# A change to a kernel

A Trainium2 kernel in raw Bass. Each change is traced through the code before it is run; then its result is given, and at the end why.

## The inputs

From the reference program:

~~~python
kernel_name = 'mk_adj_ffn_d2_adj_r2_6a599c'
~~~

The reference program's inputs, by name, type and shape:

~~~text
x: float32 [128, 128, 128]
adj: int32 [128, 128, 128]
L0_gnn_W: float32 [128, 128]
L0_gnn_a_1: float32 [128, 1]
L0_gnn_a_2: float32 [128, 1]
L0_gnn_a_12: float32 [128, 128]
L0_gnn_W_1: float32 [128, 128]
L0_gnn_W_2: float32 [128, 128]
L0_ffn_gate_w: float32 [128, 8]
L0_ffn_gate_b: float32 [8]
L0_ffn_w1: float32 [8, 128, 512]
L0_ffn_b1: float32 [8, 512]
L0_ffn_w2: float32 [8, 512, 128]
L0_ffn_b2: float32 [8, 128]
L1_gnn_W: float32 [128, 128]
L1_gnn_a: float32 [2, 128]
L1_gnn_bias: float32 [128]
L1_ffn_W_gat: float32 [128, 16]
L1_ffn_att_src: float32 [4, 4]
L1_ffn_att_dst: float32 [4, 4]
L1_ffn_b_gat: float32 [16]
L1_ffn_ln_gamma: float32 [16]
L1_ffn_ln_beta: float32 [16]
L1_ffn_W1: float32 [4, 128, 256]
L1_ffn_b1: float32 [4, 256]
L1_ffn_W2: float32 [4, 256, 128]
L1_ffn_b2: float32 [4, 128]
L1_ffn_edge_index: int32 [2, 524288]
~~~

## The kernel

This version passes the check below. Parts that the changes do not touch are left out, as marked.

~~~python
import math
from contextlib import ExitStack
import concourse.bass as bass
from concourse import mybir
ALU = mybir.AluOpType
ACT = mybir.ActivationFunctionType
F32 = mybir.dt.float32
BF16 = mybir.dt.bfloat16
I32 = mybir.dt.int32
U32 = mybir.dt.uint32
AX_X = mybir.AxisListType.X
P = 128
GRAPHS = NODES = FEAT = 128
PER = 4
GROUPS = GRAPHS // PER
# ... lines 16 to 18 left out
TOKENS = GRAPHS * NODES
# ... lines 20 to 23 left out
SLOT_GROUPS = CAPACITY // WIDE
EDGES = 524288
COLS = EDGES // P
LOG_COLS = COLS.bit_length() - 1
LOG_EDGES = EDGES.bit_length() - 1
NODE_BIT = TOKENS
LOG_NODES = TOKENS.bit_length() - 1
KEY_INSIDE = 1 << 28
# ... lines 32 to 38 stand in the diff
ROW = GAT + HEADS
TAB = ROW + HEADS
WINDOW = 24
PART_TILES = 16
PART = PART_TILES * P
BLOCK = 2 * PART
BLOCKS_MAX = EDGES // BLOCK + 1
UNIT = 4
UNITS = GRAPHS // UNIT
# ... lines 48 to 50 left out
SLOT = FEAT + 2
# ... lines 52 to 56 left out
def ge(engine, semaphore, value):
    if isinstance(value, int) and value <= 0:
        return
    engine.wait_ge(semaphore, value)
def across(ap, n):
    return bass.AP(ap.tensor, 0, [[0, P], [1, n]])
def pipeline(engine, first, step, total=GROUPS, after=0):
    for n in range(first, 4):
        step(n, n % 4)
    with engine.Fori(1, total // 4 - 1) as turn:
# ... lines 67 to 72 left out
def normalise(act, out, x, rstd, shift, g):
    for u in range(PER):
        b = g * PER + u
        last = act.activation(out[:, u, :], x[:, bass.ds(b, 1), :].rearrange("p o f -> p (o f)"), ACT.Identity,
                              bias=shift[:, bass.ds(b, 1)], scale=rstd[:, bass.ds(b, 1)])
    return last
def bn(dve, stats, x, g):
    for v in range(PER):
        q = g * PER + v
        last = dve.bn_stats(stats[:, bass.ds(q, 1), :].rearrange("p o s -> p (o s)"), x[:, bass.ds(q, 1), :].rearrange("p o f -> p (o f)"))
    return last
class Norm:
    def __init__(self, sem, tag, stats, scratch, rstd, shift):
        self.made, self.rooted, self.done = (sem(f"norm_{n}_{tag}") for n in ("step", "root", "done"))
        self.stats, self.scratch, self.rstd, self.shift = stats, scratch, rstd, shift
    def dve_before_root(self, dve):
        s, t = self.scratch, self.stats
        even, odd = t[:, :, 1], t[:, :, 4]
        dve.tensor_tensor(s[:, 0, :], even, odd, ALU.subtract).then_inc(self.made, 1)
# ... lines 92 to 109 left out
class Attention:
    def __init__(self, sem, layer, x, masked, stats, rstd, shift, ident, w, view, small, banks, masked_s, key_made):
        def s(name):
            return sem(f"g{layer}_{name}")
        self.first = layer == 0
        self.x, self.masked, self.stats, self.rstd, self.shift, self.ident, self.w = x, masked, stats, rstd, shift, ident, w
# ... lines 116 to 133 left out
    def act(self, act):
        def step(n, u):
# ... lines 136 to 158 left out
            if live(b):
                act.wait_ge(self.below_s, b + 1)
                ge(act, self.probs_turned, b - 1)
                for v in range(PER):
                    last = act.activation(self.probs[:, (u + 2) % 2, v, :], self.score[:, (u + 2) % 2, v, :], ACT.Exp,
                                          bias=self.below[:, (u + 2) % 2, v:v + 1])
                last.then_inc(self.exped, 1)
# ... lines 166 to 173 left out
    def pe(self, pe):
        w = self.w
        def step(n, u):
            b, a = n + 2, n + 3
            if live(n):
                pe.wait_ge(self.exped, n + 1)
                ge(pe, self.probsT_s, n)
                for v in range(PER):
                    last = pe.transpose(self.b_probsT[:, v, :], self.probs[:, u % 2, v, :], self.ident)
                last.then_inc(self.probs_turned, 1)
            if live(b):
# ... lines 185 to 194 left out
                for v in range(PER):
                    if self.first:
                        pe.matmul(self.b_score[:, v, :], self.queries[:, (u + 2) % 2, v, :], f[:, v, :], start=False, stop=False)
                    last = pe.matmul(self.b_score[:, v, :], f[:, v, :], w["query_side"], start=False, stop=(v == PER - 1))
                last.then_inc(self.scored, 1)
            if live(a):
                pe.wait_ge(self.normed, a + 1)
                ge(pe, self.featT_s, a)
                for v in range(PER):
                    last = pe.transpose(self.b_featT[:, v, :], self.feat[:, (u + 3) % 2, v, :], self.ident)
                last.then_inc(self.turned, 1)
            if live(n):
# ... lines 207 to 209 left out
                for v in range(PER):
                    pe.matmul(self.b_sum[:, 0, v:v + 1], self.probsT[:, v, :], w["ones"], start=True, stop=True)
                    last = pe.matmul(self.b_near[:, v, :], self.probsT[:, v, :], self.right[:, u, v, 0, :], start=True, stop=True)
                last.then_inc(self.out_s, 1)
            if live(a):
# ... lines 215 to 220 left out
                for v in range(PER):
                    last = pe.matmul(self.b_right[:, v, :, :], f[:, v, :], w["other"], start=True, stop=True)
                last.then_inc(self.righted, 1)
        pipeline(pe, -3, step)
    def dve_held(self, dve, m):
# ... lines 226 to 230 left out
        for v in range(PER):
            if self.first:
                last = dve.scalar_tensor_tensor(self.out[:, v, :], self.b_near[:, v, :], self.share[:, v:v + 1], self.right[:, m % 4, v, 1, :],
                                                ALU.mult, ALU.add)
            else:
                q = self.x[:, m * PER + v, :]
                last = dve.scalar_tensor_tensor(q, self.b_near[:, v, :], self.share[:, v:v + 1], q, ALU.mult, ALU.add)
        last.then_inc(self.held if self.first else self.updated, 1)
    def dve_scores(self, dve, b):
# ... lines 240 to 245 left out
        dve.tensor_reduce(self.below[:, b % 2, :], self.score[:, b % 2, :, :], AX_X, ALU.max, negate=True).then_inc(self.below_s, 1)
    def dve_biased(self, dve, a):
# ... lines 248 to 251 left out
        dve.tensor_tensor(self.right[:, a % 4, :, 0, :], self.b_right[:, :, 0, :],
                          self.w["bias"].unsqueeze(1).to_broadcast([P, PER, FEAT]), ALU.add).then_inc(self.right_s, 1)
    def dve_updated(self, dve, m):
        if not live(m):
            return
        mine = self.x[:, m * PER:(m + 1) * PER, :]
        if self.first:
# ... lines 259 to 261 left out
            dve.tensor_tensor(mine, mine, self.out[:, :, :], ALU.add).then_inc(self.updated, 1)
        dve.wait_ge(self.updated, m + 1)
        bn(dve, self.stats, self.x, m).then_inc(self.stats_s, 1)
class Projection:
    def __init__(self, sem, tag, x, rstd, shift, ident, weight, cols, into, view, banks):
# ... lines 267 to 269 left out
        self.normed, self.turned, self.featT_s, self.projected, self.kept = (
            sem(f"{tag}_{n}") for n in ("normed", "turned", "featT", "projected", "kept"))
        self.x, self.rstd, self.shift, self.ident, self.weight, self.cols, self.into = x, rstd, shift, ident, weight, cols, into
# ... lines 273 to 283 left out
    def pe(self, pe):
        def step(n, u):
            a = n + 1
            if live(a):
                pe.wait_ge(self.normed, a + 1)
                ge(pe, self.featT_s, a - 1)
                for v in range(PER):
                    last = pe.transpose(self.b_featT[:, (u + 1) % 2, v, :], self.feat[:, (u + 1) % 2, v, :], self.ident)
                last.then_inc(self.turned, 1)
            if live(n):
                pe.wait_ge(self.featT_s, n + 1)
                ge(pe, self.kept, n - 1)
                for v in range(PER):
                    last = pe.matmul(self.b_out[:, u % 2, v, 0:self.cols], self.featT[:, u % 2, v, :], self.weight, start=True, stop=True)
                last.then_inc(self.projected, 1)
        pipeline(pe, -1, step)
    def dve(self, dve, n):
        dve.wait_ge(self.projected, n + 1)
        dve.tensor_scalar(self.into[:, n * PER:(n + 1) * PER, :], self.b_out[:, n % 2, :, 0:self.cols], 1.0, None, ALU.mult).then_inc(self.kept, 1)
def front(nc, sem, a, x, stats, scratch, rstd, shift, masked, tab, W, fills, ident, ones, upto, row_id, wanted, counted, found,
          keys_dram, slots_dram, rows_dram, edges_dram, ids_dram):
    with ExitStack() as ctx:
        def sb(name, shape, dt=F32):
            return ctx.enter_context(nc.sbuf_tensor(name, shape, dt))
# ... lines 308 to 312 left out
        row_ids, counts, coarse = sb("row_ids", [P, SEARCHES], U32), sb("counts", [P, SEARCHES]), sb("coarse", [P, FAN])
# ... lines 314 to 320 left out
        banks = ctx.enter_context(nc.psum_tensor("banks", [P, 8, 512], F32))
# ... lines 322 to 325 left out
        edges_in, x_in, gate_in, gat_in, gat_made, key_made = (sem(n) for n in ("edges_in", "x_in", "gate_in", "gat_in", "gat_made", "key_made"))
        zeroed, slots_clear, cleared, masked_s = (sem(n) for n in ("zeroed", "slots_clear", "cleared", "masked"))
        adj_in = [sem(f"adj_in{c}") for c in range(ADJ_SLOTS)]
        made, half_ready, turned, copied, sorted_s, keys_out, ids_s, ids_out = (
            sem(f"sort_{n}") for n in ("step", "half_ready", "turned", "copied", "sorted", "keys_out", "ids", "ids_out"))
        norms = [Norm(sem, tag, stats, scratch, rstd, shift) for tag in ("gnn0", "x0", "gnn1", "gat")]
        first_stats = sem("first_stats")
        att0 = Attention(sem, 0, x, masked, stats, rstd, shift, ident,
                         {"bilinear": W["bilinear"][:, :], "key_side": W["key_col"][:, :], "query_side": W["query_row0"][:, :],
                          "other": W["both0"][:, :], "fill": fills[:, 0, :], "ones": ones[:, 0:1]}, view, att_small, banks, masked_s, key_made)
        att1 = Attention(sem, 1, x, masked, stats, rstd, shift, ident,
                         {"key_side": W["key_row1"][:, :], "query_side": W["query_row1"][:, :],
                          "bias": W["bias1"][:, :], "other": W["other1"][:, :], "fill": fills[:, 1, :], "ones": ones[:, 0:1]},
                         view, att_small, banks, masked_s, key_made)
        logits = view(2048, GRAPHS, EXPERTS)
        gate = Projection(sem, "gate", x, rstd, shift, ident, gate_w[:, :], EXPERTS, logits, view, banks)
        gat = Projection(sem, "gat", x, rstd, shift, ident, gat_w[:, :], TAB, tab, view, banks)
        grown, chosen, tot, scan, work = (view(lo, GRAPHS, EXPERTS) for lo in (3072, 4096, 5120, 6144, 7168))
        best, prob, pos, base, kept = (view(8192 + k * GRAPHS, GRAPHS) for k in range(5))
        order = view(8832, 2, EXPERTS)
        order_i = view(8848, 2, EXPERTS).bitcast(I32)
        incl, total = (banks[:, k:k + 2, :].rearrange("p b (n e) -> p (b n) e", e=EXPERTS) for k in (4, 2))
        route, exped, ranked, ordered, routed = (sem(f"route_{n}") for n in ("step", "exp", "ranked", "order", "done"))
        sent_feat = view(8944, 2, PER, SLOT)
        sent_normed, sent = sem("sent_normed"), (sem("sent_even"), sem("sent_odd"))
        STEPS = EXPERTS * SLOT_GROUPS
        w1, w2 = view(9984, 2, HIDDEN), view(11008, 2, HC, FEAT)
        RING = 5
        rows = [view(7168 + k * PER * SLOT, PER, SLOT) for k in range(RING)]
        rowsT, hid, res = view(1024, 2, WIDE), view(2048, 2, HC, WIDE), view(6144, 2, PER, FEAT)
        b_rowsT = banks[:, 0, :].rearrange("p (r i) -> p r i", r=PER)
        b_hid, b_res = banks[:, 1:4, :], banks[:, 4:6, :].rearrange("p u (r i) -> p u r i", r=PER)
        w_in, res_out = ((sem(f"x0_{n}_even"), sem(f"x0_{n}_odd")) for n in ("w", "out"))
        rows_in = [sem(f"x0_rows{k}") for k in range(RING)]
        rows_turned, rowsT_s, hid_mm, hid_s, res_mm, res_s = (sem(f"x0_{n}") for n in ("turned", "rowsT", "hid_mm", "hid", "res_mm", "res"))
        slots_v = slots_dram.rearrange("(k p r) d -> k p r d", p=P, r=PER)
        tokens_v = rows_dram.rearrange("(b i) d -> i b d", i=NODES)
# ... lines 363 to 369 stand in the diff
                names = "abcd"[:len(shape)]
                return free[:, lo:lo + math.prod(shape)].rearrange(f"p ({' '.join(names)}) -> p {' '.join(names)}", **dict(zip(names, shape)))
            hot_node = free[:, 0:BATCH * P].bitcast(BF16).rearrange("p (u c j) -> p u c j", u=2, c=BATCH)
            hot_graph = free[:, BATCH * P:3 * BATCH * P].bitcast(BF16).rearrange("p (u c j) -> p u c j", u=2, c=BATCH)
            lo = 3 * BATCH * P
            return (hot_node, hot_graph, part_of(lo, 3 * P), part_of(lo + 3 * P, 3 * P).bitcast(I32), part_of(lo + 6 * P, 2, FAN),
                    part_of(lo + 7 * P, 2, FAN).bitcast(I32))
        held, whole, below = (adjacent[:, c, 0:2 * P].bitcast(F32) for c in range(3))
# ... lines 378 to 385 stand in the diff
        BACK_AFTER = {1: 0, 2: 5, 3: 11, 4: 18, 5: 26, 6: 33}
        FIRST_THERE, FIRST_BACK = 20, 22
        ROW_STEPS = 1 + 2 * ((LOG_COLS - 1) // 2) + 1
        from_to = {}
        block = ctx.enter_context(nc.Block())
        REPEAT = 16
        def clears(table):
            return -(-(math.prod(table.shape) // P) // (CLEAR * REPEAT))
        def clear(sp, table, done):
            flat = table.rearrange("(p r) d -> p (r d)", p=P)
            width = math.gcd(flat.shape[1], CLEAR)
            for c in range(clears(table)):
                part = flat[:, c * CLEAR * REPEAT:min((c + 1) * CLEAR * REPEAT, flat.shape[1])].rearrange("p (r w) -> p r w", w=width)
                sp.dma_start(part, zeros[:, 0:width].unsqueeze(1).to_broadcast(list(part.shape))).then_inc(done, 16)
        @block.vector
        def _(dve):
# ... lines 402 to 407 left out
            def link(ins):
                step(ins)
                join()
# ... lines 411 to 425 left out
            def sort():
# ... lines 427 to 435 left out
                for k in range(LOG_COLS, LOG_EDGES + 1):
                    if k > LOG_COLS:
                        for h in (0, 1):
                            cols = slice(h * HALF, (h + 1) * HALF)
# ... lines 440 to 445 left out
                            dve.sem_inc(half_ready, 1)
# ... lines 447 to 453 left out
                    for h in (0, 1):
                        cols = slice(h * HALF, (h + 1) * HALF)
# ... lines 456 to 466 left out
                        if k < LOG_EDGES:
                            dve.sem_inc(half_ready, 1)
# ... lines 469 to 495 left out
            dve.tensor_tensor(att_part[:, :, :], att[:, :, :], gat_w[:, 0:GAT].unsqueeze(1).to_broadcast([P, 2, GAT]), ALU.mult).then_inc(gat_made, 1)
            dve.wait_ge(gat_made, 1)
            dve.tensor_reduce(gat_w[:, GAT:TAB], att_part[:, :, :].rearrange("p a (h e) -> p (a h) e", h=HEADS), AX_X, ALU.add).then_inc(gat_made, 1)
# ... lines 499 to 560 left out
            dve.sem_inc(routed, 1)
            def combine(n):
                dve.wait_ge(came[n % 2], 16 * (n // 2 + 1))
                mine = x[:, n * PER:(n + 1) * PER, :]
                dve.tensor_tensor(mine, mine, got[:, n % 2, :, :], ALU.add).then_inc(added, 1)
# ... lines 566 to 570 left out
            dve.sem_inc(sorted_s, 1)
            table, tiles = from_to["sorted"]
            hot_node, hot_graph, span, span_i, part, part_i = rank_views()
            tiles_u = tiles[:, :].bitcast(U32)
            link(dve.tensor_copy(coarse[:, :], table[:, 0:COLS:FAN]))
            link(dve.tensor_scalar(part_i[:, 0, :], coarse[:, :].bitcast(I32), LOG_NODES, NODES - 1, ALU.logical_shift_right, ALU.bitwise_and))
            link(dve.tensor_scalar(part_i[:, 1, :], coarse[:, :].bitcast(I32), LOG_NODES + 7, None, ALU.logical_shift_right))
# ... lines 578 to 580 left out
            for c in range(FAN // BATCH):
                ge(dve, counted_s, c - 1)
                cols = slice(c * BATCH, (c + 1) * BATCH)
                dve.tensor_tensor(hot_node[:, c % 2, :, :], span[:, 0:P].unsqueeze(1).to_broadcast([P, BATCH, P]),
                                  part[:, 0, cols].unsqueeze(2).to_broadcast([P, BATCH, P]), ALU.is_equal).then_inc(hot, 1)
                dve.tensor_tensor(hot_graph[:, c % 2, :, :], span[:, P:3 * P].unsqueeze(1).to_broadcast([P, BATCH, 2 * P]),
                                  part[:, 1, cols].unsqueeze(2).to_broadcast([P, BATCH, 2 * P]), ALU.is_equal).then_inc(hot, 1)
# ... lines 588 to 590 left out
            dve.wait_ge(counted_s, FAN // BATCH)
            dve.tensor_copy(held[:, :], b_held).then_inc(rank, 1)
            dve.wait_ge(summed, 2)
            rows_f = found[:, 1, :]
            link(dve.tensor_copy(whole[:, :], b_whole))
            link(dve.tensor_tensor_scan(below[:, :], ones[:, 0:1].to_broadcast([P, 2 * P]), whole[:, :], 0.0, ALU.mult, ALU.add))
            link(dve.tensor_tensor(below[:, :], below[:, :], whole[:, :], ALU.subtract))
# ... lines 598 to 605 stand in the diff
            dve.wait_ge(got_stats, GROUPS)
            norms[2].dve_before_root(dve)
            norms[2].dve_behind_root(dve)
            searched = [0]
# ... lines 610 to 622 stand in the diff
                att1.dve_biased(dve, n + 3)
                att1.dve_updated(dve, n - 1)
                if n == -2:
                    link(dve.tensor_scalar(tiles_u, table[:, :].bitcast(U32), NODE_BIT - 1, None, ALU.bitwise_and))
                    dve.sem_inc(ids_s, 1)
                if n == 0:
                    link(dve.tensor_scalar(bits[:, 6:7], row_id, 0, KEY_DROPPED, ALU.bitwise_and, ALU.bitwise_or))
# ... lines 630 to 647 stand in the diff
            sp.dma_start(pong[:, :].bitcast(I32), a["edges"][1, :].rearrange("(p f) -> p f", p=P)).then_inc(edges_in, 16)
            sp.dma_start(gat_w[:, 0:GAT], a["gat_w"]).then_inc(gat_in, 16)
            sp.dma_start(att[:, :, :], bass.AP(a["att"].tensor, 0, [[0, P], [1, 2 * GAT]]).rearrange("p (a c) -> p a c", a=2)).then_inc(gat_in, 16)
            sp.dma_start(x[:, :, :], a["x"]).then_inc(x_in, 16)
            sp.dma_start(gate_w[:, :], a["gate_w"]).then_inc(gate_in, 16)
            sp.dma_start(gate_b[:, :], across(a["gate_b"], EXPERTS)).then_inc(gate_in, 16)
            for c in range(GROUPS):
                ge(sp, masked_s, c - ADJ_SLOTS + 1)
                sp.dma_start(adjacent[:, c % ADJ_SLOTS, :], a["adj"][:, c * WIDE:(c + 1) * WIDE]).then_inc(adj_in[c % ADJ_SLOTS], 16)
            sp.wait_ge(zeroed, 1)
            clear(sp, slots_dram, slots_clear)
            clear(sp, rows_dram, unwritten)
            clear(sp, edges_dram, cleared)
            ids_tail = ids_dram[P:, :].rearrange("r (p f) -> (r p) f", f=4 * PART_TILES)
            sp.dma_start(ids_tail, zeros[:, 0:4 * PART_TILES].bitcast(U32)).then_inc(cleared, 16)
            for s in sent:
                sp.wait_ge(s, 8 * PER * GROUPS)
            for n in range(STEPS):
                ge(sp, res_s, n - RING + 1)
# ... lines 667 to 669 left out
            for n in range(GROUPS):
                ge(sp, added, n - 1)
                sp.dma_start(got[:, n % 2, :, :], tokens_v[:, n * PER:(n + 1) * PER, :]).then_inc(came[n % 2], 16)
                if n == 1:
                    sp.wait_ge(sorted_s, 1)
                    sp.dma_start(keys_dram.rearrange("(p b) f -> p (b f)", p=P), from_to["sorted"][0][:, :]).then_inc(keys_out, 16)
            sp.wait_ge(ids_s, 1)
            sp.dma_start(ids_dram[0:P, :], from_to["sorted"][1][:, :].bitcast(U32)).then_inc(ids_out, 16)
# ... lines 678 to 680 left out
        def _(pe):
            def there_or_back(n):
                pe.wait_ge(half_ready, n + 1)
                for k in range(4):
                    ge(pe, copied, 4 * n + k - 1)
                    for v in range(PER):
                        blk = n % 2 * BLOCKS // 2 + k * PER + v
                        last = pe.transpose(banks[:, 6 + k % 2, v * P:(v + 1) * P], from_to[n][0][:, blk * P:(blk + 1) * P], ident)
                    last.then_inc(turned, 1)
# ... lines 690 to 697 left out
            for lhs, to in ((upto, incl), (ones, total)):
                for h in (0, 1):
                    cols = slice(h * part_g, (h + 1) * part_g)
                    pe.matmul(to[:, cols, :], lhs[:, :], chosen[:, cols, :], start=True, stop=True).then_inc(ranked, 1)
            turns(0, 0)
            turns(0, 1)
            def turn_rows(m):
                pe.wait_ge(rows_in[m % RING], 16 * (m // RING + 1))
                ge(pe, rowsT_s, m)
                for r in range(PER):
                    last = pe.transpose(b_rowsT[:, r, :], rows[m % RING][:, r, 0:FEAT], ident)
                last.then_inc(rows_turned, 1)
# ... lines 710 to 717 left out
            def results(n):
# ... lines 719 to 722 left out
                for r in range(PER):
                    for c in range(HC):
                        last = pe.matmul(b_res[:, n % 2, r, :], hid[:, n % 2, c, r * P:(r + 1) * P], w2[:, e % 2, c, :], start=False,
                                         stop=(r == PER - 1 and c == HC - 1))
                last.then_inc(res_mm, 1)
# ... lines 728 to 742 left out
            hot_node, hot_graph = rank_views()[0:2]
            for c in range(FAN):
                pe.wait_ge(hot, c // BATCH * 2 + 2)
                last = pe.matmul(b_held, hot_node[:, c // BATCH % 2, c % BATCH, :], hot_graph[:, c // BATCH % 2, c % BATCH, :],
                                 start=(c == 0), stop=(c == FAN - 1))
                if c % BATCH == BATCH - 1:
                    last.then_inc(counted_s, 1)
# ... lines 750 to 759 stand in the diff
                for k in range(4):
                    at = n % 2 * HALF + k * 512
                    act.wait_ge(turned, 4 * n + k + 1)
                    act.activation(from_to[n][1][:, at:at + 512], banks[:, 6 + k % 2, :], ACT.Copy).then_inc(copied, 1)
            def turns(level, half):
                for h in (0, 1):
                    there_or_back(4 * level + 2 * half + h)
# ... lines 767 to 785 left out
            def copy_rows(m):
# ... lines 787 to 791 left out
                act.activation(token_of[:, m % 4, :].unsqueeze(2), rows[m % RING][:, :, FEAT:FEAT + 1], ACT.Copy, bias=float(NO_TOKEN), scale=-1.0).then_inc(token_s, 1)
# ... lines 793 to 800 left out
            def result(n):
# ... lines 802 to 804 left out
                for r in range(PER):
                    last = act.activation(res[:, n % 2, r, :], b_res[:, n % 2, r, :], ACT.Copy, scale=rows[n % RING][:, r, FEAT + 1:SLOT])
                last.then_inc(res_s, 1)
# ... lines 808 to 822 left out
            act.wait_ge(ranked_s, 1)
# ... lines 824 to 828 left out
        def _(pool):
# ... lines 830 to 835 left out
            pool.iota(order_i[:, 0, :], [[-1, EXPERTS]], base=EXPERTS, channel_multiplier=0).then_inc(ordered, 1)
            pool.iota(order_i[:, 1, :], [[CAPACITY, EXPERTS]], base=0, channel_multiplier=0).then_inc(ordered, 1)
            pool.iota(mark_i[:, :], [[-NODES, GRAPHS]], base=NO_TOKEN, channel_multiplier=-1).then_inc(ordered, 1)
            def load(e):
# ... lines 840 to 842 left out
                pool.dma_start(b2[:, h, :], bass.AP(a["b2"].tensor, e * FEAT, [[0, 1], [1, FEAT]])).then_inc(w_in[h], 16)
# ... lines 844 to 847 left out
            for n in range(GROUPS):
                pool.wait_ge(sent_normed, n + 1)
                for v in range(PER):
                    q = n * PER + v
                    pool.indirect_dma_start(slots_dram, bass.IndirectOffsetOnAxis(send[:, q:q + 1], 0), sent_feat[:, n % 2, v, :], None,
                                            bounds_check=EXPERTS * CAPACITY - 1, oob_is_err=False).then_inc(sent[n % 2], 16)
            pool.wait_ge(unwritten, clears(rows_dram) * 16)
            for n in range(STEPS):
                pool.wait_ge(res_s, n + 1)
                pool.wait_ge(token_s, n + 1)
                for r in range(PER):
                    pool.indirect_dma_start(rows_dram, bass.IndirectOffsetOnAxis(token_of[:, n % 4, r:r + 1], 0), res[:, n % 2, r, :], None,
                                            bounds_check=TOKENS - 1, oob_is_err=False).then_inc(res_out[n % 2], 16)
                if (n + 1) % SLOT_GROUPS == 0 and n // SLOT_GROUPS + 2 < EXPERTS:
                    load(n // SLOT_GROUPS + 2)
            pool.wait_ge(sorted_s, 1)
# ... lines 864 to 876 stand in the diff
    ROOT_GUESS = float(0x5F3759DF)
    with ExitStack() as ctx:
        def sb(name, shape, dt=F32):
            return ctx.enter_context(nc.sbuf_tensor(name, shape, dt))
        def ps(name, shape):
            return ctx.enter_context(nc.psum_tensor(name, shape, F32))
        beside, corner, column_end = sb("beside", [P, P]), sb("corner", [P, P]), sb("column_end", [P, P])
        degree, left, clamped = sb("degree", [P, GRAPHS]), sb("left", [P, GRAPHS + UNIT]), sb("clamped", [P, GRAPHS])
        most, flag, loops = sb("most", [P, 1]), sb("flag", [P, 4]), sb("loops", [P, 4], I32)
        unit_i, unit_f, turn_f = sb("unit_i", [P, UNITS], I32), sb("unit_f", [P, UNITS]), sb("turn_f", [P, 4])
        need_i, need, due = sb("need_i", [P, UNITS], I32), sb("need", [P, UNITS]), sb("due", [P, UNITS])
        reached, through, plan_f = sb("reached", [P, UNITS]), sb("through", [P, 4]), sb("plan_f", [P, 4])
        plan = sb("plan", [P, 2, TURNS], I32)
        first_edge = found[:, 0, 0:GRAPHS]
        last_node = sb("last_node", [P, TAB])
        ids, rows = sb("edge_ids", [P, 2, PART_TILES], U32), sb("edge_rows", [P, 2, PART_TILES, ROW])
        win, win_ids = sb("win", [P, UNIT, WINDOW * ROW]), sb("win_ids", [P, UNIT], U32)
        top, total, acc = sb("top", [P, GRAPHS, HEADS]), sb("total", [P, GRAPHS, HEADS]), sb("acc", [P, GRAPHS, GAT])
        self_w, clamp_w, wide = sb("self_w", [P, GRAPHS, HEADS]), sb("clamp_w", [P, GRAPHS, HEADS]), sb("wide", [P, GRAPHS, GAT])
        order_i, order = sb("window_order_i", [P, WINDOW], I32), sb("window_order", [P, WINDOW])
# ... lines 897 to 903 left out
        first, second, w_first, w_second = (sb(n, [P, UNIT]) for n in ("first_best", "second_best", "first_w", "second_w"))
# ... lines 905 to 911 left out
        tabled, consts_in, weights_in, drawn = (sem(f"p_{n}") for n in ("tabled", "consts_in", "weights_in", "drawn"))
        prepared, shifted, spread, turned_plan, planned, init_exp = (sem(f"p_{n}") for n in (
            "prepared", "shifted", "spread", "turned_plan", "planned", "init_exp"))
        ids_in, rows_in, rows_out = ([sem(f"e_{n}{u}") for u in (0, 1)] for n in ("ids_in", "rows_in", "rows_out"))
        picked, win_in, win_late, win_clear, win_seen, win_free = (sem(f"w_{n}") for n in (
            "picked", "in", "late", "clear", "seen", "free"))
        step_s, scored, exped, gap_s, gap_exped = (sem(f"w_{n}") for n in ("step", "scored", "exped", "gap", "gap_exped"))
        normed, turned, featT_s, hid_mm, hid_s, hid_free, res_mm, res_free, summed, out_done = (sem(f"x1_{n}") for n in (
# ... lines 920 to 932 left out
        def take(engine, semaphore, count):
            engine.wait_ge(semaphore, count)
            engine.sem_inc(semaphore, -count)
        marks = {}
        @block.vector
        def _(dve):
            made = [0]
            def link(ins, mark=None):
                ins.then_inc(prepared, 1)
                made[0] += 1
                dve.wait_ge(prepared, made[0])
                marks[mark] = made[0]
            link(dve.memset(due[:, :], 0.0))
            dve.memset(left[:, GRAPHS:GRAPHS + UNIT], 0.0).then_inc(prepared, 1)
            dve.memset(y[:, :, :], 0.0).then_inc(summed, 1)
# ... lines 948 to 952 left out
            dve.wait_ge(drawn, 7)
# ... lines 954 to 980 left out
            dve.wait_ge(spread, 1)
# ... lines 982 to 992 left out
            dve.tensor_copy(win_ids[:, :], first_edge[:, 0:UNIT]).then_inc(picked, 1)
            link(dve.tensor_copy(left[:, 0:GRAPHS], degree[:, :]))
            dve.sem_inc(planned, 1)
# ... lines 996 to 1035 left out
            def turn(came, unit, theirs, after):
                mine, theirs, after = bass.ds(unit * UNIT, UNIT), bass.ds(theirs * UNIT, UNIT), bass.ds(after * UNIT, UNIT)
# ... lines 1038 to 1047 left out
                dve.tensor_tensor(feat[:, :, :], feat[:, :, :], shift[:, mine].unsqueeze(2).to_broadcast([P, UNIT, FEAT]), ALU.add).then_inc(normed, 1)
                came()
                dve.sem_inc(win_seen, 1)
# ... lines 1051 to 1064 left out
                dve.tensor_copy(win_ids[:, :], first_edge[:, after]).then_inc(picked, 1)
# ... lines 1066 to 1069 left out
                dve.tensor_scalar(top[:, mine, :], newtop[:, :, :], 1.0, None, ALU.mult).then_inc(scored, 1)
# ... lines 1071 to 1083 left out
                dve.sem_inc(win_free, 1)
# ... lines 1085 to 1109 left out
                for best, hot in ((first, one), (second, two)):
                    then(dve.tensor_reduce(best[:, :], s4[:, :, :], AX_X, ALU.max))
                    if hot is two:
                        dve.tensor_tensor(w_second[:, :], second[:, :], first[:, :], ALU.subtract).then_inc(gap_s, 1)
# ... lines 1114 to 1128 left out
                dve.sem_inc(hid_free, 1)
                step(dve.tensor_tensor(weighed[:, :, :, :], b_res[:, :, :, :], b2[:, :, :].unsqueeze(2).to_broadcast([P, E, UNIT, FEAT]), ALU.add))
                settle()
                dve.sem_inc(res_free, 1)
# ... lines 1133 to 1137 left out
                dve.tensor_tensor(y[:, :, :], weighed[:, 0, :, :], x[:, mine, :], ALU.add).then_inc(summed, 1)
                take(dve, step_s, done[0])
            dve.sem_inc(win_free, 1)
# ... lines 1141 to 1150 left out
        def _(pool):
            pool.affine_select(out=column_end[:, :], in_=ones[:, :], compare_op=ALU.is_ge, fill=0.0, base=-(P - 1),
                               pattern=[[1, P]], channel_multiplier=0).then_inc(drawn, 1)
            pool.memset(beside[:, :], 0.0).then_inc(drawn, 1)
            pool.wait_ge(drawn, 2)
            pool.affine_select(out=beside[:, :], in_=beside[:, :], compare_op=ALU.not_equal, fill=1.0, base=-1,
                               pattern=[[-1, P]], channel_multiplier=1).then_inc(drawn, 1)
            pool.affine_select(out=corner[:, :], in_=column_end[:, :], compare_op=ALU.is_ge, fill=0.0, base=0,
                               pattern=[[0, P]], channel_multiplier=-1).then_inc(drawn, 1)
            pool.iota(unit_i[:, :], [[1, UNITS]], base=0, channel_multiplier=0).then_inc(drawn, 1)
            pool.iota(order_i[:, :], [[1, WINDOW]], base=0, channel_multiplier=0).then_inc(drawn, 1)
            pool.iota(pref_i[:, :], [[-1, E]], base=E, channel_multiplier=0).then_inc(drawn, 1)
            def gather(u):
                take(pool, ids_in[u], 16)
                for c in range(PART_TILES):
                    pool.indirect_dma_start(rows[:, u, c, :], None, table_dram,
                                            bass.IndirectOffsetOnAxis(ids[:, u, c:c + 1], 0)).then_inc(rows_in[u], 16)
            def windows(landed):
                take(pool, picked, 1)
                for v in range(UNIT):
                    pool.indirect_dma_start(win[:, v, :], None, edges_dram,
                                            bass.IndirectOffsetOnAxis(win_ids[:, v:v + 1], 0)).then_inc(landed, 16)
# ... lines 1173 to 1187 left out
            pool.sem_inc(win_clear, 1)
            with pool.Fori(0, late):
                windows(win_late)
                take(pool, win_free, 1)
                pool.inc_swdge_sem([win_late], [16 * UNIT], mode="sub")
                pool.sem_inc(win_clear, 1)
        @block.sync
        def _(sp):
            for u in (0, 1):
                sp.dma_start(ids[:, u, :], ids_v[u]).then_inc(ids_in[u], 16)
            sp.dma_start(table_dram.rearrange("(b i) c -> i b c", i=NODES), node[:, :, :]).then_inc(tabled, 16)
            sp.wait_ge(tabled, 16)
            sp.dma_start(last_node[:, :], bass.AP(table_dram.tensor, (TOKENS - 1) * TAB, [[0, P], [1, TAB]])).then_inc(consts_in, 16)
            for to, of in ((gat_b, "gat_b"), (gamma, "gamma"), (beta, "beta")):
                sp.dma_start(to[:, :], across(a[of], GAT)).then_inc(consts_in, 16)
            def pass_on(part, u, turn, windows_read):
                sp.wait_ge(rows_in[u], turn * (16 * PART_TILES))
                sp.dma_start(ids[:, u, :], ids_v[bass.ds(part + 2, 1)].rearrange("o q c -> q (o c)")).then_inc(ids_in[u], 16)
                if windows_read:
                    take(sp, win_seen, 1)
                sp.dma_start(edges_v[bass.ds(part, 1)].rearrange("o q f -> q (o f)"), rows[:, u, :, :].rearrange("p c w -> p (c w)")).then_inc(rows_out[u], 16)
# ... lines 1209 to 1218 left out
        def _(act):
# ... lines 1220 to 1226 left out
            def send(unit):
                take(act, summed, 1)
                act.dma_start(out[:, bass.ds(unit * UNIT, UNIT), :], y[:, :, :]).then_inc(out_done, 16)
            def turn(before):
# ... lines 1231 to 1236 left out
                act.sem_inc(hid_mm, -E * HC1)
# ... lines 1238 to 1252 left out
        def _(pe):
            pe.sem_inc(hid_free, 1)
            pe.sem_inc(res_free, 1)
            pe.wait_ge(drawn, 4)
            pe.matmul(b_next[:, 0:2 * GRAPHS], beside[:, :], found[:, 0, 0:2 * GRAPHS], start=True, stop=False)
            pe.matmul(b_next[:, 0:2 * GRAPHS - 1], corner[:, :], found[:, 0, 1:2 * GRAPHS], start=False, stop=False)
            pe.matmul(b_next[:, 2 * GRAPHS - 1:2 * GRAPHS], column_end[:, :], counted, start=False, stop=True).then_inc(shifted, 1)
            pe.wait_ge(prepared, marks["most"])
            pe.transpose(b_most, most[:, :].to_broadcast([P, P]), ident).then_inc(shifted, 1)
            pe.wait_ge(prepared, marks["due"])
            pe.matmul(b_due, ones[:, :], due[:, :], start=True, stop=True).then_inc(spread, 1)
            pe.wait_ge(prepared, marks["plan"])
            for c in range(4):
                last = pe.transpose(b_plan[:, c, :], plan_f[:, c:c + 1].to_broadcast([P, P]), ident)
            last.then_inc(turned_plan, 1)
            pe.wait_ge(weights_in, 64)
            def turn():
                take(pe, normed, 1)
                for v in range(UNIT):
                    last = pe.transpose(b_featT[:, v, :], feat[:, v, :], ident)
                last.then_inc(turned, 1)
# ... lines 1274 to 1280 left out
                for e in range(E):
                    for v in range(UNIT):
                        for c in range(HC1):
                            last = pe.matmul(b_res[:, e, v, :], hid[:, e * HC1 + c, v * P:(v + 1) * P], w2[:, e * HC1 + c, :], start=(c == 0), stop=(c == HC1 - 1))
                last.then_inc(res_mm, 1)
# ... lines 1286 to 1291 left out
def build(nc, a, out):
    keys_dram = nc.dram_tensor("keys", (EDGES // FAN, FAN), F32).ap()
# ... lines 1294 to 1298 left out
    with ExitStack() as top:
        in_use = []
        def sem(name):
            in_use.append(nc.alloc_semaphore(name))
            return in_use[-1]
# ... lines 1304 to 1308 left out
        def keep(name, shape, dt=F32):
            return top.enter_context(nc.sbuf_tensor(name, shape, dt))
# ... lines 1311 to 1315 left out
        ident = keep("ident", [P, P])
        ones = keep("ones", [P, P])
        upto = keep("upto", [P, P])
        row_id = keep("row_id", [P, 1], I32)
        wanted = keep("wanted", [P, SEARCHES])
        counted = keep("counted", [P, 1])
        found = keep("found", [P, 2, SEARCHES])
# ... lines 1323 to 1325 left out
        with ExitStack() as ctx:
            def sb(name, shape, dt=F32):
                return ctx.enter_context(nc.sbuf_tensor(name, shape, dt))
# ... lines 1329 to 1332 left out
            loaded, drawn, prod, made, keyed = sem("loaded"), sem("drawn"), sem("setup_product"), sem("setup_step"), sem("setup_keyed")
            block = ctx.enter_context(nc.Block())
            @block.sync
            def _(sp):
                for to, of in ((w0T, a["gnn0_wT"]), (a12, a["gnn0_a12"]), (cols0, a["gnn0_a"]), (w1, a["gnn1_w"]), (cols1, a["gnn1_aT"]),
                               (W["both0"][:, 0:P], a["gnn0_w2"]), (W["both0"][:, P:2 * P], a["gnn0_w1"]), (W["other1"], a["gnn1_wT"]), (W["bias1"], across(a["gnn1_bias"], P))):
                    sp.dma_start(to[:, :], of).then_inc(loaded, 16)
            @block.gpsimd
            def _(pool):
                pool.memset(ident[:, :], 0.0).then_inc(drawn, 1)
# ... lines 1343 to 1350 stand in the diff
                pool.affine_select(out=upto[:, :], in_=ones[:, :], compare_op=ALU.is_ge, fill=0.0, base=0,
                                   pattern=[[1, P]], channel_multiplier=-1).then_inc(drawn, 1)
                pool.wait_ge(drawn, 7)
            @block.tensor
            def _(pe):
                pe.wait_ge(loaded, 144)
                pe.matmul(ps[:, 0, 0:P], a12[:, :], w0T[:, :], start=True, stop=True).then_inc(prod, 1)
                pe.matmul(ps[:, 0, 128:130], w0T[:, :], cols0[:, :], start=True, stop=True).then_inc(prod, 1)
                pe.matmul(ps[:, 0, 130:132], w1[:, :], cols1[:, :], start=True, stop=True).then_inc(prod, 1)
                pe.wait_ge(made, 1)
                pe.matmul(ps[:, 1, 0:P], m1[:, :], w0T[:, :], start=True, stop=True).then_inc(prod, 1)
            @block.vector
# ... lines 1363 to 1369 stand in the diff
                dve.tensor_copy(m1[:, :], ps[:, 0, 0:P]).then_inc(made, 1)
                dve.tensor_copy(vec[:, :], ps[:, 0, 128:132]).then_inc(made, 1)
                dve.wait_ge(made, 2)
                dve.tensor_copy(W["key_col"][:, :], vec[:, 0:1])
                dve.tensor_copy(W["query_row0"][:, :], vec[:, 1:2].to_broadcast([P, P]))
                dve.tensor_copy(W["query_row1"][:, :], vec[:, 2:3].to_broadcast([P, P]))
                dve.tensor_copy(W["key_row1"][:, :], vec[:, 3:4].to_broadcast([P, P]))
                dve.wait_ge(drawn, 6)
                for layer, fill in enumerate((-9e15, -1e12)):
                    dve.tensor_scalar(fills[:, layer, :], ident[:, :], fill / SLOPE, None, ALU.mult)
                dve.wait_ge(prod, 4)
                dve.tensor_copy(W["bilinear"][:, :], ps[:, 1, 0:P])
        masked = keep("masked", [P, GRAPHS, NODES], BF16)
        tab = masked[:, :, :].rearrange("p b j -> p (b j)").bitcast(F32)[:, 0:GRAPHS * TAB].rearrange("p (n c) -> p n c", c=TAB)
        front(nc, sem, a, x, stats, scratch, rstd, shift, masked, tab, W, fills, ident[:, :], ones, upto, row_id[:, :], wanted, counted[:, :], found,
              keys_dram, slots_dram, rows_dram, edges_dram, ids_dram)
        renew_semaphores()
        edges_and_experts1(nc, sem, a, x, rstd, shift, tab, found, counted[:, :], ids_dram, row_id[:, :], table_dram, edges_dram, out, ident[:, :], ones)
_OUTS = [((GRAPHS, NODES, FEAT), "float32")]
# ... lines 1389 to 1435 left out
~~~

## The check

Each version is built for the chip and then run in the instruction-level simulator with its race detector on. The run must end, and the outputs must be finite and agree with the reference within bounds. A version can fail by a data race, a semaphore race, a deadlock, NaN or inf, wrong values, a read of memory that it has not written, or a refusal by the build. The simulator fills memory that was never written with NaN and refuses most reads of bytes that still belong to an earlier tile.

## Change 1, to the kernel above

~~~diff
--- before.py
+++ after.py
@@ -32,7 +32,9 @@
 KEY_CLAMPED = 2 << 28
 KEY_DROPPED = 3 << 28
 FAN = 64
+FOUR = 4
 SEARCHES = 2 * NODES
+FETCHES = SEARCHES // FOUR
 HEADS = 4
 TOP_EXPERTS = 4
 GAT = HEADS * TOP_EXPERTS
@@ -363,7 +365,7 @@
         token_s, marked, unwritten = sem("x0_token"), sem("marked"), sem("unwritten")
         got = view(0, 2, PER, FEAT)
         came, added, got_stats = (sem("got_even"), sem("got_odd")), sem("got_added"), sem("got_stats")
-        BATCH, SEARCH = 8, 8
+        BATCH, SEARCH = 8, 4
         def rank_views():
             free = from_to["sorted"][1]
             def part_of(lo, *shape):
@@ -378,8 +380,15 @@
         b_held, b_upto, b_whole = (banks[:, k, 0:2 * P] for k in (0, 1, 2))
         span_s, rank, hot, counted_s, summed, ranked_s = (sem(f"rank_{n}") for n in ("span", "step", "hot", "counted", "summed", "done"))
         flat_adj = adjacent[:, :, :].rearrange("p c f -> p (c f)").bitcast(F32)
-        fetched = flat_adj[:, 0:2 * SEARCH * FAN].rearrange("p (u c f) -> p u c f", u=2, c=SEARCH)
-        before = flat_adj[:, 2 * SEARCH * FAN:3 * SEARCH * FAN].rearrange("p (c f) -> p c f", c=SEARCH)
+        fetched = flat_adj[:, 0:4 * SEARCH * FAN].rearrange("p (u c f) -> p u c f", u=2, c=SEARCH)
+        before = flat_adj[:, 4 * SEARCH * FAN:8 * SEARCH * FAN].rearrange("p (c v f) -> p c v f", c=SEARCH // 2, v=FOUR)
+        pick, trips, far = sb("pick", [P, 1], U32), sb("trips", [P, 1], I32), sb("far", [P, 2])
+        b_rank, b_far, b_first = banks[:, 3, 0:SEARCHES], banks[:, 4, 0:1], banks[:, 6, 0:SEARCHES]
+        far_s, spread_s, trips_s, first_s, backed = (sem(f"search_{n}") for n in ("far", "spread", "trips", "first", "backed"))
+        pick_s, pair_in, pair_seen, pair_clear, pair_step = (sem(f"pair_{n}") for n in ("picked", "in", "seen", "clear", "step"))
+        def take(engine, semaphore, count):
+            engine.wait_ge(semaphore, count)
+            engine.sem_inc(semaphore, -count)
         fetched_s, compared, looked = (sem("fetched_even"), sem("fetched_odd")), sem("compared"), sem("looked")
         HALF, LEVELS, BLOCKS = COLS // 2, LOG_EDGES - LOG_COLS, COLS // P
         THERE_AFTER = {1: -1, 2: 4, 3: 10, 4: 17, 5: 24, 6: 31}
@@ -598,8 +607,23 @@
             link(dve.tensor_tensor(below[:, :], below[:, :], held[:, :], ALU.subtract))
             link(dve.tensor_tensor(below[:, :], below[:, :], b_upto, ALU.add))
             link(dve.tensor_scalar(rows_f, below[:, :], -1.0, 0.0, ALU.add, ALU.max))
-            link(dve.tensor_copy(row_ids[:, :], rows_f))
+            dve.sem_inc(rank, 1)
+            dve.wait_ge(summed, 3)
+            link(dve.tensor_copy(rows_f.rearrange("p (v c j) -> p c j v", v=FOUR, c=2), b_rank.rearrange("p (c j v) -> p c j v", c=2, v=FOUR)))
+            lead = coarse
+            link(dve.tensor_scalar(lead[:, :], rows_f[:, 0:FETCHES], float(EDGES // FAN - 2), None, ALU.min))
+            link(dve.tensor_copy(row_ids[:, 0:FETCHES], lead[:, :]))
             dve.sem_inc(ranked_s, 1)
+            link(dve.tensor_copy(row_ids[:, FETCHES:], rows_f[:, FETCHES:]))
+            link(dve.tensor_tensor(counts[:, FETCHES:].rearrange("p (v q) -> p v q", v=FOUR - 1), rows_f[:, FETCHES:].rearrange("p (v q) -> p v q", v=FOUR - 1),
+                                   lead[:, :].unsqueeze(1).to_broadcast([P, FOUR - 1, FETCHES]), ALU.subtract))
+            link(dve.tensor_reduce(far[:, 0:1], counts[:, FETCHES:], AX_X, ALU.max))
+            dve.tensor_scalar(far[:, 0:1], far[:, 0:1], 1.0, None, ALU.is_gt).then_inc(far_s, 1)
+            dve.wait_ge(spread_s, 1)
+            link(dve.tensor_scalar(far[:, 1:2], b_far, 1.0, float(SEARCHES - FETCHES - 1), ALU.min, ALU.mult))
+            link(dve.tensor_scalar(far[:, 1:2], far[:, 1:2], 1.0, None, ALU.add))
+            link(dve.tensor_copy(trips[:, :], far[:, 1:2]))
+            dve.sem_inc(trips_s, 1)
             while joined < GROUPS:
                 combine(joined)
                 joined += 1
@@ -610,13 +634,36 @@
             def search():
                 n = searched[0]
                 searched[0] += 1
-                cols = slice(n * SEARCH, (n + 1) * SEARCH)
                 dve.wait_ge(fetched_s[n % 2], 16 * SEARCH * (n // 2 + 1))
-                dve.tensor_tensor(before[:, :, :], fetched[:, n % 2, :, :],
-                                  wanted[:, cols].unsqueeze(2).to_broadcast([P, SEARCH, FAN]), ALU.is_lt).then_inc(compared, 1)
-                dve.wait_ge(compared, n + 1)
-                dve.tensor_reduce(counts[:, cols], before[:, :, :], AX_X, ALU.add).then_inc(looked, 1)
-                dve.wait_ge(looked, n + 1)
+                for h in (0, 1):
+                    lo = n * SEARCH + h * SEARCH // 2
+                    blocks = slice(lo, lo + SEARCH // 2)
+                    ge(dve, looked, 2 * n + h)
+                    dve.tensor_tensor(before[:, :, :, :], fetched[:, n % 2, h * SEARCH // 2:(h + 1) * SEARCH // 2, :].unsqueeze(2).to_broadcast([P, SEARCH // 2, FOUR, 2 * FAN]),
+                                      wanted[:, :].rearrange("p (v q) -> p q v", v=FOUR)[:, blocks, :].unsqueeze(3).to_broadcast([P, SEARCH // 2, FOUR, 2 * FAN]),
+                                      ALU.is_lt).then_inc(compared, 1)
+                    dve.wait_ge(compared, 2 * n + h + 1)
+                    dve.tensor_reduce(counts[:, :].rearrange("p (v q) -> p q v", v=FOUR)[:, blocks, :], before[:, :, :, :], AX_X, ALU.add).then_inc(looked, 1)
+            def searched_all():
+                dve.wait_ge(looked, 2 * FETCHES // SEARCH)
+                by_four = counts[:, :].rearrange("p (v q) -> p v q", v=FOUR)
+                link(dve.scalar_tensor_tensor(by_four, lead[:, :].unsqueeze(1).to_broadcast([P, FOUR, FETCHES]), float(FAN), by_four, ALU.mult, ALU.add))
+                pair, less = fetched[:, 0, 0, 0:FAN], before[:, 0, 0, 0:FAN]
+                with dve.Fori(0, dve.value_load(trips[0:1, 0:1], min_val=1, max_val=SEARCHES - FETCHES)) as m:
+                    mine = bass.ds(m + FETCHES, 1)
+                    take(dve, pair_clear, 1)
+                    dve.tensor_copy(pick[:, :], row_ids[:, mine]).then_inc(pick_s, 1)
+                    dve.wait_ge(pair_in, 16)
+                    dve.tensor_tensor(less, pair, wanted[:, mine].to_broadcast([P, FAN]), ALU.is_lt).then_inc(pair_step, 1)
+                    dve.wait_ge(pair_step, 1)
+                    dve.tensor_reduce(far[:, 0:1], less, AX_X, ALU.add).then_inc(pair_step, 1)
+                    dve.wait_ge(pair_step, 2)
+                    dve.scalar_tensor_tensor(counts[:, mine], rows_f[:, mine], float(FAN), far[:, 0:1], ALU.mult, ALU.add).then_inc(pair_step, 1)
+                    dve.wait_ge(pair_step, 3)
+                    dve.sem_inc(pair_step, -3)
+                    dve.sem_inc(pair_seen, 1)
+                link(dve.tensor_copy(rows_f.rearrange("p (c j v) -> p c j v", c=2, v=FOUR), counts[:, :].rearrange("p (v c j) -> p c j v", v=FOUR, c=2)))
+                dve.sem_inc(first_s, 1)
             for n in range(-3, GROUPS + 1):
                 att1.dve_held(dve, n - 1)
                 att1.dve_scores(dve, n + 2)
@@ -630,18 +677,17 @@
                     dve.wait_ge(ids_out, 16)
                     link(dve.tensor_scalar(tiles[:, :], table[:, :], bits[:, 6:7].bitcast(F32), None, ALU.is_lt))
                     link(dve.tensor_reduce(counted, tiles[:, :], AX_X, ALU.add))
-                if n >= 0 and n % 4 != 3:
+                if n >= 0 and n % 4 != 3 and searched[0] < FETCHES // SEARCH:
                     search()
+                if n == 26:
+                    searched_all()
             dve.wait_ge(att1.stats_s, GROUPS)
             norms[3].dve_before_root(dve)
             norms[3].dve_behind_root(dve)
             for n in range(GROUPS):
                 gat.dve(dve, n)
-                if n % 4 == 3 and searched[0] < SEARCHES // SEARCH:
-                    search()
-            while searched[0] < SEARCHES // SEARCH:
-                search()
-            dve.scalar_tensor_tensor(found[:, 0, :], rows_f, float(FAN), counts[:, :], ALU.mult, ALU.add)
+            dve.wait_ge(backed, 1)
+            dve.tensor_copy(found[:, 0, :], b_first)
         @block.sync
         def _(sp):
             sp.dma_start(ping[:, :].bitcast(I32), a["edges"][0, :].rearrange("(p f) -> p f", p=P)).then_inc(edges_in, 16)
@@ -750,10 +796,19 @@
             pe.wait_ge(rank, 1)
             pe.matmul(b_upto, upto[:, :], held[:, :], start=True, stop=True).then_inc(summed, 1)
             pe.matmul(b_whole, ones[:, :], held[:, :], start=True, stop=True).then_inc(summed, 1)
-            pe.wait_ge(ranked_s, 1)
+            pe.wait_ge(rank, 2)
+            for c in (0, 1):
+                last = pe.transpose(b_rank[:, c * GRAPHS:(c + 1) * GRAPHS], found[:, 1, c * GRAPHS:(c + 1) * GRAPHS], ident)
+            last.then_inc(summed, 1)
+            pe.wait_ge(far_s, 1)
+            pe.matmul(b_far, ones[:, :], far[:, 0:1], start=True, stop=True).then_inc(spread_s, 1)
             att1.pe(pe)
             pe.wait_ge(gat_made, 2)
             gat.pe(pe)
+            pe.wait_ge(first_s, 1)
+            for c in (0, 1):
+                last = pe.transpose(b_first[:, c * NODES:(c + 1) * NODES], found[:, 1, c * NODES:(c + 1) * NODES], ident)
+            last.then_inc(backed, 1)
         @block.scalar
         def _(act):
             def there_or_back(n):
@@ -864,13 +919,21 @@
             pool.iota(rank_views()[3], [[1, 3 * P]], base=0, channel_multiplier=0).then_inc(span_s, 1)
             pool.wait_ge(keys_out, 16)
             pool.wait_ge(ranked_s, 1)
-            for n in range(SEARCHES // SEARCH):
+            for n in range(FETCHES // SEARCH):
                 if n >= 2:
-                    pool.wait_ge(looked, n - 1)
+                    pool.wait_ge(looked, 2 * n - 2)
                 for c in range(SEARCH):
                     q = n * SEARCH + c
                     pool.indirect_dma_start(fetched[:, n % 2, c, :], None, keys_dram,
                                             bass.IndirectOffsetOnAxis(row_ids[:, q:q + 1], 0)).then_inc(fetched_s[n % 2], 16)
+            pool.wait_ge(trips_s, 1)
+            pool.sem_inc(pair_clear, 1)
+            with pool.Fori(0, pool.value_load(trips[0:1, 0:1], min_val=1, max_val=SEARCHES - FETCHES)):
+                take(pool, pick_s, 1)
+                pool.indirect_dma_start(fetched[:, 0, 0, 0:FAN], None, keys_dram, bass.IndirectOffsetOnAxis(pick[:, :], 0)).then_inc(pair_in, 16)
+                take(pool, pair_seen, 1)
+                pool.inc_swdge_sem([pair_in], [16], mode="sub")
+                pool.sem_inc(pair_clear, 1)
 def edges_and_experts1(nc, sem, a, x, rstd, shift, node, found, counted, source_ids, row_id, table_dram, edges_dram, out, ident, ones):
     E = TOP_EXPERTS
     SPAN = UNIT * NODES
@@ -1343,8 +1406,8 @@
                 pool.memset(ones[:, :], 1.0).then_inc(drawn, 1)
                 pool.iota(row_id[:, :], [[0, 1]], base=0, channel_multiplier=1).then_inc(drawn, 1)
                 for c in (0, 1):
-                    pool.iota(wanted[:, c * GRAPHS:(c + 1) * GRAPHS].bitcast(I32), [[NODES, GRAPHS]], base=0,
-                              channel_multiplier=1).then_inc(drawn, 1)
+                    pool.iota(wanted[:, :].bitcast(I32).rearrange("p (v c j) -> p c v j", v=FOUR, c=2)[:, c], [[1, FOUR], [FOUR, NODES // FOUR]], base=0,
+                              channel_multiplier=NODES).then_inc(drawn, 1)
                 pool.wait_ge(drawn, 5)
                 pool.affine_select(out=ident[:, :], in_=ident[:, :], compare_op=ALU.not_equal, fill=1.0, base=0,
                                    pattern=[[-1, P]], channel_multiplier=1).then_inc(drawn, 1)
@@ -1363,7 +1426,7 @@
             def _(dve):
                 dve.wait_ge(drawn, 5)
                 for c, base in enumerate((KEY_INSIDE, KEY_CLAMPED)):
-                    ids = wanted[:, c * GRAPHS:(c + 1) * GRAPHS].bitcast(I32)
+                    ids = wanted[:, :].bitcast(I32).rearrange("p (v c j) -> p c v j", v=FOUR, c=2)[:, c]
                     dve.tensor_scalar(ids, ids, LOG_NODES, base, ALU.logical_shift_left, ALU.bitwise_or).then_inc(keyed, 1)
                 dve.wait_ge(keyed, 2)
                 dve.wait_ge(prod, 3)
~~~

### Trace

1. Hunks in order.
 - Constants: `FOUR = 4`, `FETCHES` = 256//4 = 64.
 - `SEARCH` goes from 8 to 4.
 - Scratch: `fetched` and `before` are re-laid over `adjacent`. New tiles are `pick`, `trips`, `far`. PSUM views are `b_rank` (bank 3), `b_far` (bank 4), `b_first` (bank 6). There are ten new semaphores and `take`.
 - Vector: transposed rows, `lead`, far test, `trips`. `search` uses halves, and `searched_all` holds a dynamic loop. The tail copies `b_first`.
 - Tensor: waits `rank` 2, transposes, far matmul, final transposes.
 - Pool: 16 fetch batches, then a pair loop.
 - Setup: `wanted` is laid out as (v c j), partition = graph.

2. Shapes over `adjacent`. `fetched` covers floats 0 to 4*4*64 = 1024, viewed u=2, c=4, so f=128. `before` covers 1024 to 2048, viewed c=2, v=4, so f=128. Both agree with the `2 * FAN` broadcasts. The old code reached 1536, so 2048 needs one more 512-float slot. `held, whole, below` show three slots at least; the line that sets `ADJ_SLOTS` is left out, so whether a fourth slot exists stays an unseen premise. The new tiles add only 16 bytes per partition before padding.

3. Do the new values land under the right node? `iota` gives partition p, column (v,c,j): 128p + v + 4j, which is token graph p, node 4j+v. The pattern [[1,4],[4,32]] fits the view [P,4,32]. The shift by 14 and the `base` follow in the same view, per c. The two iotas still make `drawn` 5. Every one of the 256 columns is written, since v, c and j run over 4*2*32.

4. Rows. `below` has node on partitions and c*128+graph along the free dimension. The two transposes into `b_rank` give graph on partitions and c*128+node. The copy reads (c j v) and writes (v c j), so column v*64 + c*32 + j holds node 4j+v, matching `wanted`. Does the copy overwrite `rows_f` while TensorE reads it? `dve.wait_ge(summed, 3)` counts the two earlier matmuls plus the last transpose, and TensorE completes in program order per the Trainium skill (TensorE). Before that, `link` completes `rows_f` and `sem_inc(rank, 1)` makes 2, the first count having come from the `held` copy. Closed by those waits.

5. Arithmetic. `lead` is the v=0 row, capped at 8190. The fetch takes 128 keys from it, rows lead and lead+1, so its last key index is 8191*64+63, inside the table. Four consecutive nodes have nondecreasing rows. When row-lead is 0 or 1, lead*64 + count is exact. A row of 8191 becomes lead 8190, and all of row 8190 counts. When some difference exceeds 1, `far` becomes 1, the ones-matmul sums it over partitions, and min 1 times 191 plus 1 gives 192 trips; otherwise 1 trip. The 192 trips cover columns 64 to 255, and the v=0 columns never need repair. The single-trip case merely recomputes column 64 from its own row, with the same answer. Products reach below 2^24, so fp32 is exact.

6. Fetch batches. n=0 and 1 go at once. n=2 waits `looked` 2, set when both halves of search 0 are reduced. n=15 waits 28, which is searches 0 to 13. `fetched_s[n%2]` is awaited at 64*(n//2+1): 64 for n=0, 512 for n=15. Can batch n+2 fill the count of batch n? It is issued only after `looked` shows search n consumed, so no. `row_ids[:, 0:FETCHES]` is linked before `ranked_s`, while the later write touches columns 64 on. `held`, `whole` and `below` are no longer used by then, since `rows_f` was already computed from them.

7. Halves. h=0 writes `before` from blocks 4n, 4n+1 after `looked` 2n; h=1 waits 2n+1. `compared` counts 2n+h+1. The reduce writes `counts` columns (q,v), overwriting the differences left there, whose last reader `far` was linked. The operands have three free dimensions, as in `weighed` against `b_res`. The calls run at n = 0,1,2,4,5,6,8,9,10,12,13,14,16,17,18,20: sixteen, so `searched_all` at 26 finds `looked` able to reach 2*64/4 = 32.

8. The pair loop, first trip. Pool puts `pair_clear` at 1 after `trips_s`; Vector takes it, copies `pick`, and increments `pick_s`. Pool takes that and starts the DMA; Vector waits `pair_in` 16, steps 1, 2, 3, subtracts 3, and increments `pair_seen`. Pool takes it, subtracts 16 and increments `pair_clear`. Trip 2 can wait on `pair_in` only after `pair_clear`, so the stale 16 cannot satisfy it. `pick` is rewritten only after the DMA landed; `pair` is overwritten only after `pick_s`, behind `pair_step` 1 of the previous trip. On the last trip `pair_clear` is left at 1 with no later wait. Both engines read the same `trips[0:1, 0:1]`, linked before use on Vector and after `trips_s` on Pool. The trip counts agree, so no hang.

9. PSUM. Bank 3 is read before `far_s`. Bank 4: after `spread_s` TensorE enters `att1.pe`, whose first live step waits `normed`; that needs `norms[2]`, which Vector makes after the linked read of `b_far`. Could any attention bank meet it earlier? For n=-3 only `live(a)` is true, and its transposes stand behind that wait. Bank 6 is written by the last transposes after `gat.pe`. TensorE has seen all `featT_s`, but Vector may still read `b_out` for n=31. Which banks `b_out` has is left out. The sort's transposes use banks 6 and 7 in earlier phases; a clash looks unlikely, without proof.

10. The removed `ranked_s` wait on TensorE is replaced by `far_s`, later in Vector order. Vector waits `spread_s` while TensorE has only `rank` and `far_s` ahead, so no cycle. `first_s` follows the linked copy into `rows_f`, whose (c j v) order restores c*128+node on graph partitions. The transposes give node on partitions and c*128+graph, the layout the next phase reads from `found[:, 0]`. `backed` precedes the final copy, and `found[:, 0, :]` is fully written there.

11. Weighing: no printed line breaks an order, index or value. The riskiest new access is the reuse of `fetched[:, 0, 0, 0:FAN]` by the pair DMA, closed by `take(pool, pick_s, 1)` behind `dve.wait_ge(looked, 2 * FETCHES // SEARCH)`. What remains is unseen: the slot count under `before` and the banks of `b_out`. The forecast is a pass, with a refusal by the build or a bank-6 conflict as the lesser chances.

Verdict before the run: it passes the check (chance of passing: 80 in 100).

### Result

The version passed the check. It also gave the right result on a Trainium2 chip.

## Why change 1 passed

A near version failed with a data race:

~~~text
PsumBankConflict: PSUM bank conflict (core 0): DVE READ(banks) and the earlier PE WRITE(banks) both use PSUM bank 4, partitions 0-31, and nothing orders them: the earlier instruction is PE instruction #3483 and engine DVE is only synchronized with PE instructions through #3479.
Prior Instruction I-6912 :  PE Matmult out=[dt.float32@banks_set+2432:[[4096, 128], [1, 128]]] in=[dt.float32@ident_set:[[128, 128], [1, 128]], dt.float32@arena_set+9600:[[12032, 128], [1, 128]]] start_tensor_calc=True stop_tensor_calc=True is_transpose=True tile_size=(128, 128) tile_position=(0, 0)  update:S[g1_probs_turned]++1
[cut]
~~~

From that version to this one:

~~~diff
--- before.py
+++ after.py
@@ -620,4 +620,9 @@
             link(dve.tensor_reduce(far[:, 0:1], counts[:, FETCHES:], AX_X, ALU.max))
             dve.tensor_scalar(far[:, 0:1], far[:, 0:1], 1.0, None, ALU.is_gt).then_inc(far_s, 1)
+            dve.wait_ge(spread_s, 1)
+            link(dve.tensor_scalar(far[:, 1:2], b_far, 1.0, float(SEARCHES - FETCHES - 1), ALU.min, ALU.mult))
+            link(dve.tensor_scalar(far[:, 1:2], far[:, 1:2], 1.0, None, ALU.add))
+            link(dve.tensor_copy(trips[:, :], far[:, 1:2]))
+            dve.sem_inc(trips_s, 1)
             while joined < GROUPS:
                 combine(joined)
@@ -644,9 +649,4 @@
                 by_four = counts[:, :].rearrange("p (v q) -> p v q", v=FOUR)
                 link(dve.scalar_tensor_tensor(by_four, lead[:, :].unsqueeze(1).to_broadcast([P, FOUR, FETCHES]), float(FAN), by_four, ALU.mult, ALU.add))
-                dve.wait_ge(spread_s, 1)
-                link(dve.tensor_scalar(far[:, 1:2], b_far, 1.0, float(SEARCHES - FETCHES - 1), ALU.min, ALU.mult))
-                link(dve.tensor_scalar(far[:, 1:2], far[:, 1:2], 1.0, None, ALU.add))
-                link(dve.tensor_copy(trips[:, :], far[:, 1:2]))
-                dve.sem_inc(trips_s, 1)
                 pair, less = fetched[:, 0, 0, 0:FAN], before[:, 0, 0, 0:FAN]
                 with dve.Fori(0, dve.value_load(trips[0:1, 0:1], min_val=1, max_val=SEARCHES - FETCHES)) as m:
~~~

The place that could most easily break is bank 4. `b_far` is `banks[:, 4, 0:1]`; TensorE writes it once, with `.then_inc(spread_s, 1)`, and then enters `att1.pe(pe)`, which also writes bank 4.

The near version read `b_far` inside `searched_all`, called at `n == 26`. Its `dve.wait_ge(spread_s, 1)` orders the read after the far matmul only; it does not hold back later matmuls. The message names a PE transpose into `banks` that increments `g1_probs_turned`, the `pe.transpose(self.b_probsT...` of the attention. PE instruction #3483 is beyond #3479, the last one Vector had synchronized with. The reading Vector instruction is not named, but the only PSUM read among the lines that the repair moves is the `tensor_scalar` on `b_far`, in bank 4.

Here that read is linked before `norms[2].dve_before_root(dve)`. The first live attention step on TensorE waits on `self.normed`, which needs those norms (the ScalarE lines between are left out). So no attention write to bank 4 can meet the read.

The deciding rule is on the Trainium skill's PSUM page, and the message applies it: two engines on one bank and quadrant must be ordered, whatever the columns. By that page the near version could raise `PSUM_COLLISION` on a chip; no chip run of it is shown.

The trace in hindsight. Step 9 decided it: it places the linked read of `b_far` before `norms[2]`, and TensorE's first attention work behind `normed`. That is the order the near version lacked. It rests partly on the left-out lines linking the norms to `normed`. Step 11 ranks the pair DMA into `fetched[:, 0, 0, 0:FAN]` as riskiest, while the near run shows the bank 4 read was the tighter place.

Step 2 left the slot count under `before` open; the build and the run settle that the space exists. Step 9 left open whether Vector's last reads of `b_out` meet the bank 6 transposes; the simulator reported no conflict, and the chip run gave the right result, though the separating lines remain unprinted.

To carry over. When a one-off PSUM result shares a bank with a later phase, check that its reader finishes before something that phase waits on; a wait on the producer's semaphore does not hold back the producer's later writes to that bank.
